# A change to a kernel

A Trainium2 kernel in raw Bass. Each change is traced through the code before it is run; then its result is given, and at the end why.

## The inputs

From the reference program:

~~~python
kernel_name = 'mk_prb_d1_jaxref_r4_e2324d'
_drawn_inputs = setup_inputs
def setup_inputs(seed: int=0):
    np.random.seed(seed)
    _w = jnp.asarray
    def _L0_attn_setup():
        import jax, jax.numpy as jnp
        import numpy as np
        import math
        N_HEADS = 16
        DIM = 256
        B, S = (2, 512)
        def _split_heads(x, n_heads):
            b, s, d = x.shape
            dh = d // n_heads
            return x.reshape(b, s, n_heads, dh).transpose(0, 2, 1, 3)
        key = jax.random.key(seed)
        ks = jax.random.split(key, 9)
        std = 0.02
        inp = {'query': jax.random.normal(ks[0], (B, S, DIM), dtype=jnp.float32), 'mask': jnp.ones((B, S), dtype=jnp.int64), 'q_w': jax.random.normal(ks[1], (DIM, DIM), dtype=jnp.float32) * std, 'q_b': jnp.zeros((DIM,), dtype=jnp.float32), 'k_w': jax.random.normal(ks[2], (DIM, DIM), dtype=jnp.float32) * std, 'k_b': jnp.zeros((DIM,), dtype=jnp.float32), 'v_w': jax.random.normal(ks[3], (DIM, DIM), dtype=jnp.float32) * std, 'v_b': jnp.zeros((DIM,), dtype=jnp.float32), 'out_w': jax.random.normal(ks[4], (DIM, DIM), dtype=jnp.float32) * std, 'out_b': jnp.zeros((DIM,), dtype=jnp.float32)}
        return inp
    _L0_attn_in = _L0_attn_setup()
    def _L0_ffn_setup():
        import jax, jax.numpy as jnp
        import numpy as np
        FP8_MAX = 448.0
        def quant_fp8(x):
            amax = jnp.max(jnp.abs(x)).astype(jnp.float32)
            scale = jnp.minimum(FP8_MAX / jnp.maximum(amax, 1e-12), FP8_MAX)
            x_fp8 = jnp.clip(x * scale, -FP8_MAX, FP8_MAX).astype(jnp.float8_e4m3fn)
            return (x_fp8, 1.0 / scale)
        key = jax.random.key(seed)
        k1, k2, k3 = jax.random.split(key, 3)
        B, S, IN, OUT = (4, 2048, 256, 256)
        input = jax.random.normal(k1, (B, S, IN), dtype=jnp.float32)
        bound = 1.0 / np.sqrt(IN)
        weight = jax.random.uniform(k2, (OUT, IN), dtype=jnp.float32, minval=-bound, maxval=bound)
        bias = jax.random.uniform(k3, (OUT,), dtype=jnp.float32, minval=-bound, maxval=bound)
        return {'input': input, 'weight': weight, 'bias': bias}
    _L0_ffn_in = _L0_ffn_setup()
    _d = {'L0_attn_query': _L0_attn_in['query'], 'L0_attn_mask': _L0_attn_in['mask'], 'L0_attn_q_w': _L0_attn_in['q_w'], 'L0_attn_q_b': _L0_attn_in['q_b'], 'L0_attn_k_w': _L0_attn_in['k_w'], 'L0_attn_k_b': _L0_attn_in['k_b'], 'L0_attn_v_w': _L0_attn_in['v_w'], 'L0_attn_v_b': _L0_attn_in['v_b'], 'L0_attn_out_w': _L0_attn_in['out_w'], 'L0_attn_out_b': _L0_attn_in['out_b'], 'L0_ffn_weight': _L0_ffn_in['weight'], 'L0_ffn_bias': _L0_ffn_in['bias']}
    _x0 = _d['L0_attn_query']
    _d['L0_attn_query'] = jax.random.normal(jax.random.fold_in(jax.random.key(seed), 1), (1, 4096, 256), dtype=_x0.dtype)
    del _x0
    return _d
def setup_inputs(seed=0):
    import zlib
    import numpy as np
    out = dict(_drawn_inputs(seed))
    spreads = {'L0_attn_q_b': (0.0, 0.8),
     'L0_attn_k_b': (0.0, 0.8),
     'L0_attn_v_b': (0.0, 0.316),
     'L0_attn_out_b': (0.0, 0.1)}
    factors = {'L0_attn_q_w': 8.0, 'L0_attn_k_w': 8.0, 'L0_attn_v_w': 8.0}
    for name, (base, spread) in spreads.items():
        noise = np.random.default_rng([zlib.crc32(name.encode()), seed]).standard_normal(out[name].shape)
        drawn = base * np.exp(spread * noise) if base else spread * noise
        out[name] = jnp.asarray(drawn.astype(out[name].dtype))
    for name, factor in factors.items():
        out[name] = (out[name] * factor).astype(out[name].dtype)
    return out
~~~

## The kernel

This version passes the check below. Parts that the changes do not touch are left out, as marked.

~~~python
from contextlib import ExitStack
import concourse.bass as bass
from concourse import mybir
ALU = mybir.AluOpType
ACT = mybir.ActivationFunctionType
AX = mybir.AxisListType
F32 = mybir.dt.float32
BF16 = mybir.dt.bfloat16
F32R = mybir.dt.float32r
I32 = mybir.dt.int32
P = 128
HEADS = 16
# ... lines 13 to 17 left out
PARTS = 2
# ... lines 19 to 21 left out
GROUPS = 2
# ... lines 23 to 30 left out
LEAD = 3
WIDE = 2
BUFS = 3
RING = 16
VCOLS = 32
def program(nc, x, wq, bq, wk, bk, wv, bv, wo, bo, wf, bf, out):
    _, S, D = x.shape
    DH = D // HEADS
    KD = D // P
    NT = S // P
    CHUNK = 512
    CT = CHUNK // P
    NCH = S // CHUNK
    QB = 4
    UQ = QB * CHUNK
    UNITS = S // UQ
    KT = S // P
    STEPS = UNITS * KT
    UT = UQ // P
# ... lines 50 to 54 left out
    ROW_LOADS = 16 * GROUPS * PARTS
    D_ROWS = (KT // 2 - 1, KT - 1)
    A_ROWS = [kt for kt in range(KT) if kt not in D_ROWS]
# ... lines 58 to 62 left out
    UE = UT4 // WIDE
    HT, HE = UNITS * UT4, UNITS * UE
    AK = CHUNK // UT
    SCALE = float(DH) ** -0.5
    UNIT = LOG2E * 2.0 ** 23
    NH1 = HEADS + 1
# ... lines 69 to 72 left out
    with ExitStack() as ctx:
        def sb(name, shape, dt=F32):
            return ctx.enter_context(nc.sbuf_tensor(name, shape, dt))
        def sem(name):
            return ctx.enter_context(nc.semaphore(name))
        x_all = sb("x_all", [P, NT, D])
        xn_all = sb("xn_all", [P, NT, D])
        ctx_all = xn_all
        v_all = sb("v_all", [P, NT, D])
        d_probs = sb("d_probs", [P, QB * CHUNK])
        w_sb = {n: sb(f"w_{n}", [P, KD, D]) for n in "of"}
# ... lines 84 to 88 left out
        bf_sb = sb("bf_sb", [P, 2, D])
        ident = sb("ident", [P, P])
        ones = sb("ones", [P, 1])
# ... lines 92 to 98 left out
        out_scale = sb("out_scale", [P, 1])
# ... lines 100 to 109 left out
        xnc = [probs[:, i * CT * D:(i + 1) * CT * D].rearrange("p (t d) -> p t d", t=CT) for i in range(2)]
        xnTc = [probs[:, (2 + i) * CT * D:(3 + i) * CT * D].rearrange("p (k c) -> p k c", k=KD) for i in range(2)]
        xnT_again = [probs[:, i * CT * D:(i + 1) * CT * D].rearrange("p (k c) -> p k c", k=KD) for i in range(4)]
        for at, i in enumerate((4, 5, 0, 1)):
            words = probs[:, 4 * CT * D + at * PART_WORDS:4 * CT * D + (at + 1) * PART_WORDS]
            parts[i] = words.rearrange("p (a c) -> p a c", a=PARTS)
        mcol = sb("mcol", [P, UT])
        mpart = sb("mpart", [P, S // CHUNK])
        neg = sb("neg", [P, P // UT, UT])
        neg_full = sb("neg_full", [P, UT])
        neg_row = sb("neg_row", [PARTS * UT, P])
        o_sb = sb("o_sb", [P, CHUNK])
        o_junk = sb("o_junk", [P, CHUNK])
        o_inf = sb("o_inf", [P, UNITS * HEADS])
        rden = sb("rden", [P, UT])
        all_ok = sb("all_ok", [P, 2])
        flag = sb("flag", [1, 1], I32)
        xq = w_sb["f"][:, :, :].rearrange("p k n -> p (k n)")
# ... lines 128 to 134 stand in the diff
        o_out = [qt[0], qt[1]]
        banks = ctx.enter_context(nc.psum_tensor("banks", [P, 8, CHUNK], F32))
        acc = banks[:, 6, :]
        misc = banks[:, 7, :]
        x_in = [sem("x_in_first"), sem("x_in_rest")]
        q_scaled = sem("q_scaled")
        w_in = {n: sem(f"w_in_{n}") for n in "qkvof"}
# ... lines 142 to 157 left out
        lo_done = sem("lo_done")
        parts_saved = [sem(f"parts_saved{i}") for i in range(6)]
        v_mm = sem("v_mm")
        v_done = sem("v_done")
        flag_ok = sem("flag_ok")
# ... lines 163 to 169 stand in the diff
        proj_done = sem("proj_done")
        y_done = sem("y_done")
        res_done = sem("res_done")
        out_ready = sem("out_ready")
        out_saved = [sem(f"out_saved{i}") for i in range(2)]
# ... lines 175 to 180 stand in the diff
                self.q_in = [sem(f"{tag}_q_in{i}") for i in range(2)]
                self.k_in = [sem(f"{tag}_k_in{i}") for i in range(2)]
                self.row_in = [sem(f"{tag}_row_in{i}") for i in range(2)]
                self.v_in = [sem(f"{tag}_v_in{i}") for i in range(2)]
                self.st_done = sem(f"{tag}_st_done")
                self.exp_done = sem(f"{tag}_exp_done")
                self.pv_done = sem(f"{tag}_pv_done")
                self.acc_free = sem(f"{tag}_acc_free")
                self.misc_full = sem(f"{tag}_misc_full")
                self.misc_free = sem(f"{tag}_misc_free")
                self.neg_ready = sem(f"{tag}_neg_ready")
                self.row_ready = sem(f"{tag}_row_ready")
                self.max_half = sem(f"{tag}_max_half")
# ... lines 194 to 199 stand in the diff
        first = Pass("a", False)
        second = Pass("b", True)
        LO_0, SAVED_0, V_0 = 4, 16, 4
        EXP_0 = 2 * HE
        PV_0 = STEPS
        ACC_0 = 1
        OUT_0 = 16
        FIRST_MAX = (3, 4)
        TURN_FIRST = 5
        def bank_of(o, par):
            return banks[:, 2 + 2 * par + o, :]
# ... lines 211 to 217 left out
        for e in range(UE):
            SUM_ORDER += [(e, i, None, None, kt) for i, kt in enumerate(A_ROWS) if exp_of(QB * i + QB - 1) == e]
# ... lines 220 to 230 left out
        out_v = out.rearrange("b s d -> (b s) d").rearrange(tok, p=P)
        block = ctx.enter_context(nc.Block())
        @block.sync
        def _(sp):
            wn = {"q": wq, "k": wk, "v": wv, "o": wo, "f": wf}
            def load_w(n):
                sp.dma_start(w_sb[n][:, :, :], wn[n].rearrange("(k p) n -> p k n", p=P)).then_inc(w_in[n], 16)
            def load_x(t0, t1, s):
                sp.dma_start(x_all[:, t0:t1, :], x_v[:, t0:t1, :]).then_inc(s, 16)
# ... lines 240 to 245 left out
            for i, b in enumerate((bq, bk)):
# ... lines 247 to 251 left out
            load_x(24, 32, x_in[1])
            load_w("f")
            load_w("o")
            for t, b in ((bo_sb, bo), (bf_sb, bf)):
                for i in range(2):
# ... lines 257 to 263 stand in the diff
                sp.sem_inc(parts_saved[i], SAVED_0)
            for c in (first, second):
                sp.sem_inc(c.exp_done, EXP_0)
                sp.sem_inc(c.pv_done, PV_0)
                sp.sem_inc(c.acc_free, ACC_0)
            def save_parts(n, cc, par, half):
                cols = bass.ds(cc * CHUNK + par * UQ, CHUNK)
                for o in range(2):
# ... lines 272 to 277 left out
                    if half == 0:
                        sp.dma_start(dram[HEADS * DH:NH1 * DH], buf[0:DH, :, :]).then_inc(saved, 16)
            def save_chunk(cc, par):
                n = cc * 2 + par
                sp.wait_ge(lo_done, n * 2 + (LO_0 + 1))
                sp.dma_start(xnT_dram[:, :, bass.ds(n * CHUNK, CHUNK)], xnTc[par][:, :, :]
                             ).then_inc(xT_saved[par], 16)
                save_parts(n, cc, par, 0)
            with sp.Fori(0, NCH // 2 - 1) as cc:
# ... lines 287 to 318 left out
            def load_rows(c, u, count):
                sp.wait_ge(c.row_ready, count)
                for i in range(PARTS):
                    for g in range(GROUPS):
                        at = g * GROUP + KROWS + i
                        sp.dma_start(q_st[at:at + 1, u * UG:(u + 1) * UG].rearrange("o (t c) -> o t c", c=P),
                                     neg_row[i * UT + g * GT:i * UT + (g + 1) * GT, :]).then_inc(c.row_in[u], 16)
# ... lines 326 to 346 left out
            def attend(c):
                if c.full:
                    load_first_head(c)
                    load_rows(c, 0, 1)
                with sp.Fori(0, HEADS) as h:
                    nxt = sp.snap(h + 1)
                    if not c.full:
                        sp.wait_ge(xq_used, h + 1)
                        half_cols = xnT_dram.rearrange("p k s -> p (k s)")
                        sp.dma_start(xq, half_cols[:, bass.ds(h * CHUNK, CHUNK)]).then_inc(xq_in, 16)
                    load_rows(c, 1, h * 2 + 2)
                    sp.wait_ge(c.st_done, h * HE + UE)
                    load_q(c, nxt, 0)
                    sp.wait_ge(c.st_done, h * HE + (exp_of(UT4 + UT4 // 2 - 1) + 1))
                    load_k(c, nxt, 0)
                    if not c.full:
                        load_rows(c, 0, h * 2 + 3)
                    sp.wait_ge(c.st_done, h * HE + HE)
                    load_k(c, nxt, 1)
                    load_q(c, nxt, 1)
                    if c.full:
                        load_rows(c, 0, h * 2 + 3)
# ... lines 369 to 387 stand in the diff
            def constant(ins):
                count[0] += 1
                ins.then_inc(consts, 1)
                pool.wait_ge(consts, count[0])
            constant(pool.memset(ident[:, :], 0.0))
            constant(pool.affine_select(out=ident[:, :], in_=ident[:, :], compare_op=ALU.not_equal, fill=1.0, base=0,
# ... lines 394 to 398 left out
            constant(pool.memset(ones[:, :], 1.0))
            constant(pool.memset(zeros[:, :], 0.0))
            constant(pool.memset(neg[:, :, :], 0.0))
            def stage_chunk(n, par):
                pool.tensor_copy(xnc[par][:, :, :], xn_all[:, bass.ds(n * CT, CT), :]).then_inc(xnc_ready, 1)
            pool.wait_ge(xn_ready, 1)
            stage_chunk(1, 1)
            with pool.Fori(0, NCH // 2 - 1) as cc:
# ... lines 407 to 415 left out
            def attend(c):
                with pool.Fori(0, HEADS) as h:
                    for half in range(2):
# ... lines 419 to 421 left out
                        pool.tensor_copy(v_st[:, rows, 0:DH].rearrange("p (c i) d -> p c i d", i=CT),
                                         src[:, :, :, bass.ds(h * DH, DH)]).then_inc(c.v_in[half], 1)
            attend(first)
            pool.wait_ge(flag_ready, 1)
# ... lines 426 to 430 left out
        def _(act):
# ... lines 432 to 434 left out
            def copy_turned(n, par, save_count):
                for k in range(KD):
# ... lines 437 to 439 left out
                    act.activation(xnTc[par][:, k, :], banks[:, k, :], ACT.Copy).then_inc(xT_ready, 1)
# ... lines 441 to 447 left out
            act.wait_ge(w_in["q"], 16)
            act.activation(w_sb["q"][:, :, :], w_sb["q"][:, :, :], ACT.Copy, scale=SCALE * UNIT).then_inc(q_scaled, 1)
            copy_turned(0, 0, SAVED_0)
            act.wait_ge(bias_in, 16 * 8)
            act.activation(qk_bias[:, 0, :], qk_bias[:, 0, :], ACT.Copy, scale=SCALE * UNIT).then_inc(q_scaled, 1)
# ... lines 453 to 466 left out
            act.activation(table_pad[:, :], ones[:, :], ACT.Exp)
# ... lines 468 to 472 left out
            def attend(c):
                def exps(h, e):
                    tile = e * WIDE
                    at = tile % RING * CHUNK
                    act.wait_ge(c.st_done, h * HE + (e + 1))
                    used = max(ring_user(i) for i in range(tile, tile + WIDE))
                    act.wait_ge(c.pv_done, h * STEPS + (PV_0 + used + 1))
                    bank = WIDE * (e % BUFS)
                    act.activation(probs[:, at:at + WIDE * CHUNK].rearrange("p (t c) -> p t c", t=WIDE),
                                   banks[:, bank:bank + WIDE, :], ACT.Exp, scale=1.0 / UNIT).then_inc(c.exp_done, 1)
                if c.full:
                    with act.Fori(0, HEADS) as h:
                        for e in range(HE):
                            exps(h, e)
                else:
# ... lines 488 to 496 stand in the diff
                attend(second)
# ... lines 498 to 509 stand in the diff
            def link(ins):
                links[0] += 1
                ins.then_inc(ln_chain, 1)
                dve.wait_ge(ln_chain, links[0])
            def make_scale(i):
# ... lines 515 to 517 left out
                link(dve.tensor_scalar(s, r, FP8_MAX, FP8_MAX, ALU.mult, ALU.min))
                link(dve.reciprocal(inv, s))
            def quantise(dst, src, s, step):
                y, c, r = (t[:, :] for t in qt)
                step(dve.tensor_scalar(y, src, s, None, ALU.mult))
                step(dve.tensor_scalar(c.bitcast(I32), y.bitcast(I32), EXPONENT_BITS, None, ALU.bitwise_and))
                step(dve.tensor_scalar(c, c, FP8_MIN_NORMAL, ROUND_TO_3_BITS, ALU.max, ALU.mult))
                step(dve.tensor_tensor(r, y, c, ALU.add))
# ... lines 526 to 533 left out
            def row_stats(g):
                done[0] = 0
                for i in range(8):
                    last = dve.bn_stats(stats[:, i, :], x_all[:, bass.ds(g * 8 + i, 1), :].rearrange("p o d -> p (o d)"))
                ln_step(g, last)
            def normalise_rows(g):
# ... lines 540 to 548 left out
                dve.scalar_tensor_tensor(out=ln[:, 0, :], in0=ln[:, 4, :], scalar=0.25, in1=ln[:, 3, :],
                                         op0=ALU.mult, op1=ALU.add).then_inc(var_ready, 1)
# ... lines 551 to 556 left out
                for i in range(8):
                    tile = bass.ds(g * 8 + i, 1)
                    last = dve.tensor_scalar(xn_all[:, tile, :], x_all[:, tile, :], ln[:, 5, i:i + 1],
                                             ln[:, 4, i:i + 1], ALU.subtract, ALU.mult)
                    if i == CT - 1 and isinstance(g, int) and g == 0:
                        last.then_inc(xn_first, 1)
                last.then_inc(xn_ready, 1)
                assert done[0] == LN_LINKS
            def remainders(n, par, half, outputs=(0, 1)):
                for o in outputs:
                    buf = parts[buffer_of(o, par, n - NCH if half else None)]
                    dve.wait_ge(hi_done, n * 2 + (o + 1))
                    dve.scalar_tensor_tensor(out=buf[:, 1, :].bitcast(F32R), in0=bank_of(o, par),
                                             scalar=qk_bias[:, o, half:half + 1], in1=buf[:, 0, :],
                                             op0=ALU.add, op1=ALU.subtract).then_inc(lo_done, 1)
            def values(n):
                for b in range(2):
                    dve.wait_ge(v_mm, n * 2 + (b + 1))
                    dve.tensor_tensor(v_all[:, bass.ds(n * CT + 2 * b, 2), :],
                                      banks[:, 6 + b, :].rearrange("p (t d) -> p t d", t=2), bv_sb[:, :, :],
                                      ALU.add).then_inc(v_done, 1)
# ... lines 578 to 592 left out
            wf_flat = w_sb["f"][:, :, :].rearrange("p k n -> p (k n)")
# ... lines 594 to 596 left out
            def largest():
                dve.wait_ge(w_in["f"], 16)
# ... lines 599 to 601 left out
            def quantise_weight():
                dve.wait_ge(lo_done, LO_0 + 4 * NCH)
                quantise(w8T[:, :, :].rearrange("p k n -> p (k n)"), wf_flat, fscale[:, 1, 2:3], link
                         ).then_inc(xq_used, 1)
                dve.wait_ge(xq_used, 1)
            QUANT_STEPS = 6
# ... lines 608 to 616 stand in the diff
                def maxima(job0, link0):
                    if c.full:
                        with dve.Fori(0, UT) as i:
                            for kb in range(S // CHUNK):
                                dve.wait_ge(c.misc_full, i * (S // CHUNK) + (job0 + kb + 1))
                                dve.tensor_reduce(mpart[:, kb:kb + 1], misc, AX.X, ALU.max).then_inc(c.misc_free, 1)
                            dve.wait_ge(c.misc_free, i * (S // CHUNK) + (job0 + S // CHUNK))
                            chain(dve.tensor_reduce(mcol[:, bass.ds(i, 1)], mpart[:, :], AX.X, ALU.max),
                                  i + (link0 + 1))
                        link0 = link0 + UT
                    else:
                        some_maxima(job0)
                        dve.wait_ge(c.misc_free, job0 + c.max_jobs)
                    minus_maxima(job0 + c.max_jobs, link0)
                def some_maxima(job):
                    dve.wait_ge(c.misc_full, job + 1)
                    dve.tensor_reduce(mcol[:, :], misc.rearrange("p (t k) -> p t k", t=UT), AX.X, ALU.max
                                      ).then_inc(c.misc_free, 1)
# ... lines 635 to 637 left out
                def negate(link0):
                    above = 0.0 if c.full else HEADROOM * UNIT
# ... lines 640 to 642 left out
                def to_rows(job):
# ... lines 644 to 647 left out
                    dve.sem_inc(c.misc_free, 1)
# ... lines 649 to 658 left out
                def d_exponentials(h, u, d, half, job):
# ... lines 660 to 663 left out
                    if d or half:
                        dve.wait_ge(c.d_ready, h * (UNITS * len(D_ROWS) * 2) + done)
                    for i in range(2):
                        dve.wait_ge(c.misc_full, job + (i + 1))
                        dve.tensor_scalar(words[:, i * CHUNK:(i + 1) * CHUNK], misc, -EXP_BIAS, EXP_BIAS,
                                          ALU.max, ALU.add).then_inc(c.misc_free, 1)
                    dve.wait_ge(c.misc_free, job + 2)
# ... lines 671 to 678 left out
                    dve.scalar_tensor_tensor(out=result, in0=bits[:, :], scalar=POLY[0], in1=bits[:, :],
                                             op0=ALU.add, op1=ALU.mult).then_inc(c.d_chain, 1)
                    for j in (1, 2):
                        dve.wait_ge(c.d_chain, steps + (2 + j))
                        dve.scalar_tensor_tensor(out=result, in0=result, scalar=POLY[j], in1=bits[:, :],
                                                 op0=ALU.add, op1=ALU.mult).then_inc(c.d_chain, 1)
                    dve.wait_ge(c.d_chain, steps + D_STEPS)
                    dve.scalar_tensor_tensor(out=result, in0=result, scalar=POLY[3], in1=powers[:, :],
                                             op0=ALU.add, op1=ALU.mult).then_inc(c.d_ready, 1)
                def normalise(h, u, link0):
# ... lines 689 to 691 left out
                    for cc in range(NCH // 2):
                        tiles = slice(cc * CT, (cc + 1) * CT)
                        last = dve.tensor_tensor(dst[:, cc, u, :, bass.ds(h * DH, DH)], sums[:, tiles, 0:DH],
                                                 rden[:, tiles].unsqueeze(2).to_broadcast([P, CT, DH]), ALU.mult)
                    last.then_inc(c.chain, 1)
                if not c.full:
                    for n in range(NCH):
                        if n == TURN_FIRST:
                            dve.wait_ge(c.misc_free, c.max_jobs)
# ... lines 701 to 720 left out
                with dve.Fori(0, HEADS) as h:
# ... lines 722 to 728 left out
                    take_sums(h, 0, lk + MAX_LINKS)
                    normalise(h, 0, lk + (MAX_LINKS + SUM_LINKS - 2))
# ... lines 731 to 735 left out
                    lk = lk + (MAX_LINKS + SUM_LINKS)
                    maxima(job + QB * len(D_ROWS), lk)
                    if not c.full:
# ... lines 739 to 743 left out
                            dve.wait_ge(quant_chain, h * QUANT_STEPS + qn[0])
                        quantise(x8T[:, :, :].rearrange("p k s -> p (k s)")[:, bass.ds(h * CHUNK, CHUNK)], xq,
                                 fscale[:, 0, 2:3], qstep).then_inc(xq_used, 1)
                        two = x_all[:, bass.ds(h * 2, 2), :]
                        qstep(dve.tensor_tensor(two, two, bo_sb[:, :, :], ALU.add))
# ... lines 749 to 782 stand in the diff
            for n in "kv":
                pe.wait_ge(w_in[n], 16)
            def turn(n, par):
                pe.wait_ge(xnc_ready, n)
                turn_tiles(xnc[par])
            def turn_tiles(src):
                for k in range(KD):
                    for j in range(CT):
                        last = pe.transpose(banks[:, k, j * P:(j + 1) * P], src[:, j, k * P:(k + 1) * P],
                                            ident[:, :])
                    last.then_inc(turned, 1)
            def chunk_columns(xT, o):
                return xT.rearrange("f (i j p) -> f j i p", i=CT, j=QB) if o == 0 else xT
            def project(n, par, half, xT, outputs=(0, 1)):
                for o in outputs:
                    pe.wait_ge(lo_done, n * 2 + (LO_0 - 4 + o + 1))
                    for k in range(KD):
                        last = pe.matmul(bank_of(o, par),
                                         w_sb["qk"[o]][:, k, half * P:(half + 1) * P],
                                         chunk_columns(xT[:, k, :], o), start=(k == 0), stop=(k == KD - 1))
                    last.then_inc(qk_done, 1)
            def project_v(n, par):
                for b in range(2):
                    pe.wait_ge(v_done, n * 2 + (V_0 - 2 + b + 1))
                    for j in range(2):
                        for k in range(KD):
                            t = 2 * b + j
                            last = pe.matmul(banks[:, 6 + b, j * D:(j + 1) * D],
                                             xnTc[par][:, k, t * P:(t + 1) * P], w_sb["v"][:, k, :],
                                             start=(k == 0), stop=(k == KD - 1))
                    last.then_inc(v_mm, 1)
# ... lines 814 to 827 left out
            def attend(c):
                def misc_job(job, ready):
                    if ready:
                        pe.wait_ge(c.misc_free, job)
                def max_part(u, g, job, count, ready=True):
# ... lines 833 to 837 left out
                    for t in range(GT):
                        at, to = u * UG + t * P, (g * GT + t) * AK
                        last = pe.matmul(misc[:, to:to + AK], q_top[rows, at:at + P], k_top[rows, 0:AK],
                                         start=True, stop=True)
                    last.then_inc(c.misc_full if g == GROUPS - 1 else c.max_half, 1)
                def all_max_jobs(u, job0, loads, first_unit=False):
                    for s in (c.q_in[u], *c.k_in):
                        pe.wait_ge(s, loads)
                    for i in range(UT):
                        g, t = divmod(i, GT)
                        rows, at = slice(g * GROUP, g * GROUP + KROWS), u * UG + t * P
                        for kb in range(S // CHUNK):
                            if i or kb or not first_unit:
                                pe.wait_ge(c.misc_free, job0 + (i * (S // CHUNK) + kb))
                            pe.matmul(misc, q_mm[rows, at:at + P], k_mm[rows, kb * CHUNK:(kb + 1) * CHUNK],
                                      start=True, stop=True).then_inc(c.misc_full, 1)
                def turn_maxima(job, count):
                    misc_job(job, True)
                    pe.wait_ge(c.neg_ready, count)
                    pe.transpose(misc[:, 0:P], neg[:, :, :].rearrange("p a t -> p (a t)"), ident[:, :]).then_inc(c.misc_full, 1)
                def scores(h, e, before_unit=None):
                    nxt, e = divmod(e, HE)
                    u, r0 = e // UE, e % UE * WIDE
                    if r0 == 0:
                        if before_unit:
                            before_unit(u, nxt)
                        pe.wait_ge(c.row_in[u], h * ROW_LOADS + ROW_LOADS * (1 + nxt))
                        pe.wait_ge(c.q_in[u], h * LOADS + LOADS * (1 + nxt))
                    pe.wait_ge(c.exp_done, h * HE + (EXP_0 + nxt * HE + e - BUFS + 1))
                    for r in range(r0, r0 + WIDE):
                        i, qb = divmod(r, QB)
                        if u == 0 and r % (UT4 // 2) == 0:
                            pe.wait_ge(c.k_in[r // (UT4 // 2)], h * LOADS + LOADS * (1 + nxt))
                        last = score_tile(banks[:, WIDE * (e % BUFS) + r - r0, :], A_ROWS[i], u, qb)
                    last.then_inc(c.st_done, 1)
# ... lines 873 to 877 left out
                def d_scores(h, u, d, qb, job):
                    pe.wait_ge(c.misc_free, job)
                    if u == 0 and qb == 0:
                        pe.wait_ge(c.k_in[D_ROWS[d] // (KT // 2)], h * LOADS + LOADS)
                    score_tile(misc, D_ROWS[d], u, qb).then_inc(c.misc_full, 1)
                def weighted_sum(h, u, n):
# ... lines 884 to 889 left out
                    if d is None:
                        pe.wait_ge(c.exp_done, h * HE + (EXP_0 + u * UE + exp_of(QB * i + QB - 1) + 1))
                        for qb in range(QB):
                            at = (u * UT4 + QB * i + qb) % RING * CHUNK
                            last = pe.matmul(banks[VCOLS * qb:VCOLS * (qb + 1), 6, :], v_st[:, kt, :],
                                             probs[:, at:at + CHUNK], start=first_one, stop=last_one,
                                             tile_position=(0, VCOLS * qb))
                    else:
                        cols = slice(half * (CHUNK // 2), (half + 1) * (CHUNK // 2))
                        pe.wait_ge(c.d_ready, h * (UNITS * len(D_ROWS) * 2) + (u * len(D_ROWS) + d + 1) * 2)
                        for qb in range(QB):
                            last = pe.matmul(banks[VCOLS * qb:VCOLS * (qb + 1), 6, cols], v_st[:, kt, :],
                                             d_probs[:, qb * CHUNK:(qb + 1) * CHUNK][:, cols], start=False,
                                             stop=False, tile_position=(0, VCOLS * qb))
                    if half != 0:
                        last.then_inc(c.pv_done, 1)
                if c.full:
                    all_max_jobs(0, 0, LOADS, True)
                    pe.wait_ge(c.misc_free, c.max_jobs)
# ... lines 909 to 923 left out
                JOB0 = c.max_jobs + 1
                for e in range(LEAD):
                    if e in (1, 2) and not c.full:
                        pe.wait_ge(lo_done, LO_0 + 4 * NCH - 2 * (2 - e))
                    scores(0, e)
                def one_head(h):
                    D_JOBS = QB * len(D_ROWS)
                    job_of = [h * c.head_jobs + (JOB0 + u * c.unit_jobs) for u in range(UNITS)]
                    jobs = {}
                    for u in range(UNITS):
                        for d, slots in enumerate(D_SLOTS):
                            for qb, e in enumerate(slots):
                                jobs[u * UE + e] = (
                                    lambda u=u, d=d, qb=qb: d_scores(h, u, d, qb, job_of[u] + (QB * d + qb)))
                        if not c.full:
                            for g, e in enumerate(MAX_SLOTS):
                                jobs[u * UE + e] = lambda u=u, g=g: max_part(1 - u, g, job_of[u] + D_JOBS, h * 2 + (2 + u))
                            jobs[u * UE + MAX_TURN] = (
                                lambda u=u: turn_maxima(job_of[u] + (D_JOBS + c.max_jobs), h * 2 + (2 + u)))
                    def maximum_first(u, nxt):
                        j0 = job_of[1 - u] + D_JOBS
# ... lines 945 to 951 stand in the diff
                            pe.wait_ge(c.k_in[0], h * LOADS + LOADS * (1 + u))
                        if e in jobs:
                            jobs[e]()
                        for n, entry in enumerate(SUM_ORDER):
                            if entry[0] == e % UE:
                                weighted_sum(h, u, n)
                if c.full:
                    with pe.Fori(0, HEADS) as h:
                        one_head(h)
# ... lines 961 to 1004 stand in the diff
    import numpy as _np
    import concourse.bacc as _bacc
    from concourse import mybir as _mybir
    from concourse.bass_utils import run_bass_kernel_spmd as _run
# ... lines 1009 to 1022 left out
~~~

## The check

Each version is built for the chip and then run in the instruction-level simulator with its race detector on. The run must end, and the outputs must be finite and agree with the reference within bounds. A version can fail by a data race, a semaphore race, a deadlock, NaN or inf, wrong values, a read of memory that it has not written, or a refusal by the build. The simulator fills memory that was never written with NaN and refuses most reads of bytes that still belong to an earlier tile.

## Change 1, to the kernel above

~~~diff
--- before.py
+++ after.py
@@ -128,7 +128,6 @@
         qt = [sb("qt0", [P, CHUNK]), sb("qt1", [P, CHUNK]), o_junk]
         x8T = sb("x8T", [P, KD, S], BF16)
         w8T = sb("w8T", [P, KD, D], BF16)
-        cx = xnc[0]
         ctxT = xnTc[0]
         y_sb = [parts[2 + i][:, 0, :].bitcast(BF16)[:, 0:CHUNK] for i in range(2)]
         res = [o_sb, o_junk]
@@ -163,7 +162,6 @@
         flag_sum = sem("flag_sum")
         flag_ready = sem("flag_ready")
         pass2_end = sem("pass2_end")
-        cx_ready = sem("cx_ready")
         c_turned = sem("c_turned")
         cT_ready = sem("cT_ready")
         ffn_done = sem("ffn_done")
@@ -175,6 +173,9 @@
         xq_in = sem("xq_in")
         xq_used = sem("xq_used")
         quant_chain = sem("quant_chain")
+        GROUPS_OUT = NT // CT
+        OUT_ORDER = [g for u in range(UNITS) for g in range(GROUPS_OUT) if g % UNITS == u]
+        FLAG_AT = 5
         class Pass:
             def __init__(self, tag, full):
                 self.full = full
@@ -194,6 +195,11 @@
                 self.chain = sem(f"{tag}_chain")
                 self.d_chain = sem(f"{tag}_d_chain")
                 self.d_ready = sem(f"{tag}_d_ready")
+                self.max_links = 2 + full * UT
+                self.sum_links = 2 if full else 3
+                self.head_links = UNITS * (self.max_links + self.sum_links)
+                self.sums_written = [HEADS * self.head_links + self.max_links
+                                     - (UNITS - 1 - u) * (self.max_links + self.sum_links) for u in range(UNITS)]
                 self.max_jobs = UT * (S // CHUNK) if full else 1
                 self.unit_jobs = QB * len(D_ROWS) + self.max_jobs + 1
                 self.head_jobs = UNITS * self.unit_jobs
@@ -257,7 +263,7 @@
                     sp.dma_start(t[:, i, :], b.partition_broadcast(P)).then_inc(bias_in, 16)
             for s, n in ((lo_done, LO_0), (v_done, V_0),
                          (y_done, 2), (res_done, 2), (out_ready, 2),
-                         (out_saved[0], OUT_0), (out_saved[1], OUT_0), (c_turned, 1),
+                         (out_saved[0], OUT_0), (out_saved[1], OUT_0),
                          (xT_saved[0], SAVED_0), (xT_saved[1], SAVED_0)):
                 sp.sem_inc(s, n)
             for i in range(6):
@@ -369,19 +375,23 @@
                 for u in range(2):
                     sp.wait_ge(c.q_in[u], LOADS * NH1)
                     sp.wait_ge(c.k_in[u], LOADS * NH1)
+            def outputs(again):
+                for i, g in enumerate(OUT_ORDER):
+                    n = again * GROUPS_OUT + i
+                    for b in range(2):
+                        sp.wait_ge(out_ready, n * 2 + (b + 1 + 2))
+                        sp.dma_start(out_v[:, g * CT + 2 * b:g * CT + 2 * b + 2, :],
+                                     o_out[b][:, :].rearrange("p (t d) -> p t d", t=2)).then_inc(out_saved[b], 16)
+                for b in range(2):
+                    sp.wait_ge(out_saved[b], OUT_0 + 16 * (again + 1) * GROUPS_OUT)
             attend(first)
+            outputs(0)
             sp.wait_ge(flag_ready, 1)
             ok = sp.value_load(flag[0:1, 0:1], min_val=0, max_val=P)
             with sp.If(ok < P):
                 attend(second)
                 sp.wait_ge(pass2_end, 3)
-            with sp.Fori(0, NT // 4) as g:
-                for b in range(2):
-                    sp.wait_ge(out_ready, g * 2 + (b + 1 + 2))
-                    sp.dma_start(out_v[:, bass.ds(g * 4 + 2 * b, 2), :],
-                                 o_out[b][:, :].rearrange("p (t d) -> p t d", t=2)).then_inc(out_saved[b], 16)
-            for b in range(2):
-                sp.wait_ge(out_saved[b], OUT_0 + 16 * (NT // 4))
+                outputs(1)
         @block.gpsimd
         def _(pool):
             count = [0]
@@ -488,9 +498,17 @@
                     for h in range(HEADS):
                         for e in range(HE):
                             exps(h, e)
-                for e in range(LEAD):
-                    exps(HEADS, e)
+                if c.full:
+                    for e in range(LEAD):
+                        exps(HEADS, e)
+            def outputs(again):
+                for i in range(GROUPS_OUT):
+                    n = again * GROUPS_OUT + i
+                    for b in range(2):
+                        act.wait_ge(c_turned, n + 1)
+                        act.activation(ctxT[:, b, :], banks[:, b, :], ACT.Copy).then_inc(cT_ready, 1)
             attend(first)
+            outputs(0)
             act.wait_ge(flag_ready, 1)
             ok = act.value_load(flag[0:1, 0:1], min_val=0, max_val=P)
             with act.If(ok < P):
@@ -498,12 +516,7 @@
                 act.wait_ge(second.exp_done, EXP_0 + HEADS * HE + LEAD)
                 act.sem_inc(pass2_end, 1)
                 act.wait_ge(pass2_end, 3)
-            with act.Fori(0, NT // 4) as g:
-                act.wait_ge(c_turned, g + 1)
-                act.activation(cx[:, :, :], ctx_all[:, bass.ds(g * 4, 4), :], ACT.Copy).then_inc(cx_ready, 1)
-                for b in range(2):
-                    act.wait_ge(c_turned, g + 2)
-                    act.activation(ctxT[:, b, :], banks[:, b, :], ACT.Copy).then_inc(cT_ready, 1)
+                outputs(1)
         @block.vector
         def _(dve):
             links = [0]
@@ -608,9 +621,7 @@
             D_STEPS = 5
             qn = [0]
             def attend(c):
-                MAX_LINKS = 2 + c.full * UT
-                SUM_LINKS = 2 if c.full else 3
-                HEAD_LINKS = 2 * (MAX_LINKS + SUM_LINKS)
+                MAX_LINKS, SUM_LINKS, HEAD_LINKS = c.max_links, c.sum_links, c.head_links
                 def chain(ins, count):
                     ins.then_inc(c.chain, 1)
                     dve.wait_ge(c.chain, count)
@@ -749,34 +760,42 @@
                     take_sums(h, 1, lk + MAX_LINKS)
                     normalise(h, 1, lk + (MAX_LINKS + SUM_LINKS - 2))
                 dve.wait_ge(c.chain, HEADS * HEAD_LINKS + MAX_LINKS)
+            def outputs(again):
+                for i, g in enumerate(OUT_ORDER):
+                    n = again * GROUPS_OUT + i
+                    for b in range(2):
+                        dve.wait_ge(out_ready, n * 2 + (b + 1))
+                        dve.wait_ge(ffn_done, n * 2 + (b + 1))
+                        dve.scalar_tensor_tensor(out=y_sb[b], in0=banks[:, 4 + b, :], scalar=out_scale[:, 0:1],
+                                                 in1=bf_sb[:, :, :].rearrange("p t d -> p (t d)"), op0=ALU.mult,
+                                                 op1=ALU.add).then_inc(y_done, 1)
+                    for b in range(2):
+                        dve.wait_ge(proj_done, n * 2 + (b + 1))
+                        dve.tensor_tensor(res[b][:, :].rearrange("p (t d) -> p t d", t=2),
+                                          banks[:, 2 + b, :].rearrange("p (t d) -> p t d", t=2),
+                                          x_all[:, g * CT + 2 * b:g * CT + 2 * b + 2, :], ALU.add).then_inc(res_done, 1)
+                        dve.wait_ge(res_done, n * 2 + (b + 1 + 2))
+                        dve.wait_ge(y_done, n * 2 + (2 + 2))
+                        dve.wait_ge(out_saved[b], n * 16 + OUT_0)
+                        dve.tensor_tensor(o_out[b][:, :], res[b][:, :], y_sb[b], ALU.add).then_inc(out_ready, 1)
+                    if not again and i == FLAG_AT:
+                        dve.wait_ge(flag_sum, 1)
+                        dve.tensor_copy(flag[0:1, 0:1], misc[0:1, 0:1]).then_inc(flag_ready, 1)
             attend(first)
             link(dve.tensor_reduce(all_ok[:, 0:1], o_inf[:, :], AX.X, ALU.add))
             dve.tensor_scalar(all_ok[:, 1:2], all_ok[:, 0:1], 0.0, None, ALU.is_equal).then_inc(flag_ok, 1)
-            dve.wait_ge(flag_sum, 1)
-            dve.tensor_copy(flag[0:1, 0:1], misc[0:1, 0:1]).then_inc(flag_ready, 1)
+            outputs(0)
             dve.wait_ge(flag_ready, 1)
             ok = dve.value_load(flag[0:1, 0:1], min_val=0, max_val=P)
             with dve.If(ok < P):
+                dve.wait_ge(c_turned, GROUPS_OUT)
+                for b in range(2):
+                    dve.wait_ge(out_saved[b], OUT_0 + 16 * GROUPS_OUT)
                 attend(second)
                 dve.wait_ge(second.misc_free, HEADS * second.head_jobs + second.max_jobs + 1)
                 dve.sem_inc(pass2_end, 1)
                 dve.wait_ge(pass2_end, 3)
-            with dve.Fori(0, NT // 4) as g:
-                for b in range(2):
-                    dve.wait_ge(out_ready, g * 2 + (b + 1))
-                    dve.wait_ge(ffn_done, g * 2 + (b + 1))
-                    dve.scalar_tensor_tensor(out=y_sb[b], in0=banks[:, 4 + b, :], scalar=out_scale[:, 0:1],
-                                             in1=bf_sb[:, :, :].rearrange("p t d -> p (t d)"), op0=ALU.mult,
-                                             op1=ALU.add).then_inc(y_done, 1)
-                for b in range(2):
-                    dve.wait_ge(proj_done, g * 2 + (b + 1))
-                    dve.tensor_tensor(res[b][:, :].rearrange("p (t d) -> p t d", t=2),
-                                      banks[:, 2 + b, :].rearrange("p (t d) -> p t d", t=2),
-                                      x_all[:, bass.ds(g * 4 + 2 * b, 2), :], ALU.add).then_inc(res_done, 1)
-                    dve.wait_ge(res_done, g * 2 + (b + 1 + 2))
-                    dve.wait_ge(y_done, g * 2 + (2 + 2))
-                    dve.wait_ge(out_saved[b], g * 16 + OUT_0)
-                    dve.tensor_tensor(o_out[b][:, :], res[b][:, :], y_sb[b], ALU.add).then_inc(out_ready, 1)
+                outputs(1)
         @block.tensor
         def _(pe):
             pe.wait_ge(consts, 9)
@@ -945,7 +964,8 @@
                         all_max_jobs(u, j0, h * LOADS + LOADS * (1 + nxt))
                         turn_maxima(j0 + c.max_jobs, h * 2 + (2 if u else 3))
                     for e in range(HE):
-                        scores(h, e + LEAD, maximum_first if c.full else None)
+                        if c.full or h < HEADS - 1 or e + LEAD < HE:
+                            scores(h, e + LEAD, maximum_first if c.full else None)
                         u = e // UE
                         if not c.full and e % UE == MAX_SLOTS[0]:
                             pe.wait_ge(c.q_in[1 - u], h * LOADS + LOADS * (1 + u))
@@ -961,44 +981,56 @@
                 else:
                     for h in range(HEADS):
                         one_head(h)
-                pe.wait_ge(c.exp_done, EXP_0 + HEADS * HE + LEAD)
+                pe.wait_ge(c.exp_done, EXP_0 + HEADS * HE + c.full * LEAD)
+            def outputs(c, again):
+                for i, g in enumerate(OUT_ORDER):
+                    n, u = again * GROUPS_OUT + i, g % UNITS
+                    if not again and i == FLAG_AT:
+                        pe.wait_ge(c.misc_free, HEADS * c.head_jobs + c.max_jobs + 1)
+                        pe.wait_ge(flag_ok, 1)
+                        pe.matmul(misc[0:1, 0:1], all_ok[:, 1:2], ones[:, :], start=True, stop=True).then_inc(flag_sum, 1)
+                    if i % (GROUPS_OUT // UNITS) == 0:
+                        pe.wait_ge(c.chain, c.sums_written[u])
+                    for b in range(2):
+                        if n:
+                            pe.wait_ge(cT_ready, n * 2 - 1 + b)
+                        for j in range(2):
+                            for k in range(KD):
+                                last = pe.transpose(banks[:, b, (2 * k + j) * P:(2 * k + j + 1) * P],
+                                                    ctx_all[:, g * CT + 2 * b + j, k * P:(k + 1) * P], ident[:, :])
+                    last.then_inc(c_turned, 1)
+                    for b in range(2):
+                        pe.wait_ge(y_done, n * 2 + (b + 1))
+                        for j in range(2):
+                            for k in range(KD):
+                                tile = (g * CT + 2 * b + j) * P
+                                last = pe.matmul(banks[:, 4 + b, j * D:(j + 1) * D], x8T[:, k, tile:tile + P],
+                                                 w8T[:, k, :], start=(k == 0), stop=(k == KD - 1))
+                        last.then_inc(ffn_done, 1)
+                    for b in range(2):
+                        pe.wait_ge(cT_ready, n * 2 + (b + 1))
+                        pe.wait_ge(res_done, n * 2 + (b + 1))
+                        for j in range(2):
+                            for k in range(KD):
+                                last = pe.matmul(banks[:, 2 + b, j * D:(j + 1) * D],
+                                                 ctxT[:, b, (2 * k + j) * P:(2 * k + j + 1) * P], w_sb["o"][:, k, :],
+                                                 start=(k == 0), stop=(k == KD - 1))
+                        last.then_inc(proj_done, 1)
+            pe.wait_ge(w_in["o"], 16)
             attend(first)
-            pe.wait_ge(first.misc_free, HEADS * first.head_jobs + first.max_jobs + 1)
-            pe.wait_ge(flag_ok, 1)
-            pe.matmul(misc[0:1, 0:1], all_ok[:, 1:2], ones[:, :], start=True, stop=True).then_inc(flag_sum, 1)
+            pe.wait_ge(xq_used, HEADS + 1)
+            outputs(first, 0)
             pe.wait_ge(flag_ready, 1)
             ok = pe.value_load(flag[0:1, 0:1], min_val=0, max_val=P)
             with pe.If(ok < P):
+                pe.wait_ge(y_done, 2 + 2 * GROUPS_OUT)
+                pe.wait_ge(res_done, 2 + 2 * GROUPS_OUT)
+                pe.wait_ge(cT_ready, 2 * GROUPS_OUT)
                 attend(second)
                 pe.wait_ge(second.misc_free, HEADS * second.head_jobs + second.max_jobs + 1)
                 pe.sem_inc(pass2_end, 1)
                 pe.wait_ge(pass2_end, 3)
-            pe.wait_ge(w_in["o"], 16)
-            with pe.Fori(0, NT // 4) as g:
-                pe.wait_ge(cx_ready, g + 1)
-                for b in range(2):
-                    for j in range(2):
-                        for k in range(KD):
-                            last = pe.transpose(banks[:, b, (2 * k + j) * P:(2 * k + j + 1) * P],
-                                                cx[:, 2 * b + j, k * P:(k + 1) * P], ident[:, :])
-                last.then_inc(c_turned, 1)
-                for b in range(2):
-                    pe.wait_ge(y_done, g * 2 + (b + 1))
-                    for j in range(2):
-                        for k in range(KD):
-                            last = pe.matmul(banks[:, 4 + b, j * D:(j + 1) * D],
-                                             x8T[:, k, bass.ds(g * (4 * P) + (2 * b + j) * P, P)], w8T[:, k, :],
-                                             start=(k == 0), stop=(k == KD - 1))
-                    last.then_inc(ffn_done, 1)
-                for b in range(2):
-                    pe.wait_ge(cT_ready, g * 2 + (b + 1))
-                    pe.wait_ge(res_done, g * 2 + (b + 1))
-                    for j in range(2):
-                        for k in range(KD):
-                            last = pe.matmul(banks[:, 2 + b, j * D:(j + 1) * D],
-                                             ctxT[:, b, (2 * k + j) * P:(2 * k + j + 1) * P], w_sb["o"][:, k, :],
-                                             start=(k == 0), stop=(k == KD - 1))
-                    last.then_inc(proj_done, 1)
+                outputs(second, 1)
 _INS = ["L0_attn_query", "L0_attn_q_w", "L0_attn_q_b", "L0_attn_k_w", "L0_attn_k_b", "L0_attn_v_w", "L0_attn_v_b",
         "L0_attn_out_w", "L0_attn_out_b", "L0_ffn_weight", "L0_ffn_bias"]
 def kernel(**inputs):
~~~

### Trace

1. Hunks in order.
 - Setup: `cx` and `cx_ready` go; `GROUPS_OUT`, `OUT_ORDER` and `FLAG_AT` arrive; `Pass` gains link counts; the initial `c_turned` increment is removed.
 - Sync: stores of `o_out` become `outputs(0)`, before the flag, and `outputs(1)` inside the `If`.
 - ACT: the three exponentials of head 16 are dropped when not full; the copy to `cx` goes and `ctxT` copies remain.
 - DVE: the output loop is unrolled in `OUT_ORDER`; the flag copy moves behind i = 5; waits precede `attend(second)`.
 - PE: the last three `scores` of the partial pass go, and the `exp_done` total shrinks; transposes read `ctx_all`; the flag matmul moves to i = 5; new waits use `c.chain`, `xq_used` and `cT_ready`.

2. Constants. S = 4096 gives NT = 32, CT = 4, NCH = 8, UQ = 2048, UNITS = 2 and GROUPS_OUT = 8. `OUT_ORDER` is 0,2,4,6,1,3,5,7. Every group appears once, so all 32 tiles are stored, two per DMA.

3. Do the dropped scores starve anyone? Before the heads PE makes LEAD = 3 `st_done` increments. Heads 0 to 14 make HE each, and head 15 makes HE - 3, for a total of 16*HE. The largest sync wait is `h * HE + HE` at h = 15, also 16*HE. ACT's last wait is `15*HE + HE`. ACT then makes 16*HE `exp_done` increments, and PE waits `EXP_0 + HEADS * HE + c.full * LEAD`, which with full = 0 is exactly that. The max and turn jobs of head 15 stay in the e loop outside the new `if`, so `row_ready` 33 for `load_rows(c, 0, h * 2 + 3)` is still produced. Nobody hangs.

4. What did the dropped scores wait for? `scores(15, HE)` waited for `row_in[0]`, `q_in[0]` and `k_in[0]` of head 16. Sync still waits for `q_in` and `k_in` at `LOADS * NH1`, but the printed lines show no wait for the last `row_in[0]`. Those DMAs write rows of `q_st` and read `neg_row`. `outputs(0)` names neither. Only `attend(second)` would rewrite them, and it runs only with `ok < P`. If the fallback runs, this pair may be unordered; on the ordinary route nothing conflicts. Whether the drawn data keeps `ok` at P cannot be computed from the printed lines; the pass is plainly meant as a fallback for overflow. This stays a residual risk.

5. Is `ctx_all` complete when PE reads it? Pass 1 has `max_links` 2, `sum_links` 3 and `head_links` 10. `sums_written` is [160 + 2 - 5, 162] = [157, 162]. DVE ends with `HEADS * HEAD_LINKS + MAX_LINKS` = 162, after `normalise(h, 1, ...)`. Going back from it, unit 1 of head 15 adds two links of maxima and three of sums, so `normalise(15, 0)`'s `last.then_inc(c.chain, 1)` makes 157. The visible `lk = lk + (MAX_LINKS + SUM_LINKS)` agrees. The Trainium skill's TensorEngine page calls DVE's queue strict FIFO, and the increment sits on the last write. PE waits 157 at i = 0 and 162 at i = 4.

6. Does unit 0 really hold the even groups? `normalise` writes `dst[:, cc, u, ...]`, and chunks are numbered `n = cc * 2 + par` with column `cc * CHUNK + par * UQ`. Unit 0 is thus chunks 0,2,4,6. While DVE still writes tiles 4..7, 12..15 and so on for unit 1, PE reads tiles 0..3, 8..11, 16..19 and 24..27. These are disjoint bytes.

7. New operand: `pe.transpose(banks[...], ctx_all[...], ident)`. `ctx_all` is `xn_all`, F32 by `sb`'s default, [128,128] per slice; `ident` is F32 and `banks` F32. `turn_maxima` transposes the F32 `neg` with the same identity, so dtype and memory are legal. Columns (2k+j)*128 for j, k in 0..1 cover 0, 128, 256 and 384, thus all 512 columns of the bank. ACT copies all 512, so no word of `ctxT` is left unwritten.

8. Banks 0 and 1 across trips. At n = 0 the wait is skipped, and their last readers were exponentials, closed by the `exp_done` wait. At n = 1 PE waits `cT_ready` 1 then 2; at n = 4, 7 then 8; at n = 7, 13 then 14. ACT raises 2n+1 and 2n+2 in trip n, so each bank has been read first. ACT waits `c_turned` n + 1. With the initial increment gone, trip 0 needs 1, which is the true first completion. For `ctxT` reuse, trip n's transposes follow projection n - 1 on PE, and the PSUM page states that MATMULs complete in program order. The same order covers `probs`, whose columns 2048..3071 are `ctxT`: the weighted sums that read them are finished by `c_turned` 1.

9. Banks 2 to 5. Feed-forward waits `y_done` 2n + b + 1 with seed 2: trip 0 passes, trip 1 needs 3 and 4, trip 7 needs 15 and 16, each made by the preceding trip's read. Projection on banks 2 and 3 has the same numbers with `res_done`. DVE waits `ffn_done` and `proj_done` at 2n + b + 1. No engine meets another in a bank. Bank 6 may still be read by the last sums, but output work never writes it.

10. `x8T` used to be protected by the flag chain. PE now waits `xq_used >= HEADS + 1` = 17. `quantise_weight` contributes one and 16 heads one each, attached to quantise's final instruction. It closes for `w8T` too. `w_sb["o"]` has the earlier `w_in["o"]` wait, with its DMA issued before the saving loop.

11. Scratch: `o_out` is `qt[0..1]`, used by quantise. DVE writes it only after `ffn_done`, hence after `xq_used` 17. `res` is `o_sb`/`o_junk`; DVE's last reads of those are behind the 162 wait. `y_sb` lies in `parts[2..3]`, whose allocation is left out; its writer and size are unchanged.

12. Stores. Sync waits `out_ready` 2n + b + 3: 3, 4 on trip 0; 11, 12 on trip 4; 17, 18 on trip 7. DVE gives exactly these. DVE overwrites only after `out_saved[b] >= 16n + 16`: seed on trip 0, 128 on trip 7. Only one DMA per semaphore is in flight, which answers the DMA page's warning about shared counts. Sync ends at 16 + 128 = 144.

13. Flag cycle? At i = 5 PE waits `misc_free` total and `flag_ok`; DVE raised both before `outputs(0)`. PE then makes `flag_sum`, continues with trip 5, and DVE, after finishing trip 5, waits `flag_sum` and copies bank 7 into `flag`. PE's later trips never touch bank 7. ACT and sync finish their outputs before waiting `flag_ready`, so nobody holds up the other. Pool merely reads the flag sooner.

14. Forecast: the riskiest new access is PE reading `ctx_all` during the last unit's normalisation, closed by `pe.wait_ge(c.chain, c.sums_written[u])` and disjoint tiles. The printed counts all meet on the ordinary route. Left over are the unobserved final row load if the fallback runs, and unseen aliases. A pass is expected.

Verdict before the run: it passes the check (chance of passing: 82 in 100).

### Result

The version failed with a semaphore race.

~~~text
SemaphoreRace: The program ends on core 0 but no engine of the core is ordered after these semaphore increments. Wait for each on core 0 before the program ends (a plain Pool drain also waits for Pool's own DMAs):
  semaphore $157 a_row_in0: SP (I-323) (incremented it to 1040), SP (I-324) (incremented it to 1056), SP (I-325) (incremented it to 1072), SP (I-326) (incremented it to 1088)
~~~

## Trying a fix

Step 4 found the missing wait but judged the ordinary route safe. `a_row_in0` is `first.row_in[0]`; 1040 to 1088 are the four increments of its seventeenth load, since `ROW_LOADS * NH1` is 64 * 17 = 1088. Sync must await that total beside `q_in` and `k_in`.

~~~diff
--- before.py
+++ after.py
@@ -376,4 +376,5 @@
                     sp.wait_ge(c.q_in[u], LOADS * NH1)
                     sp.wait_ge(c.k_in[u], LOADS * NH1)
+                sp.wait_ge(c.row_in[0], ROW_LOADS * NH1)
             def outputs(again):
                 for i, g in enumerate(OUT_ORDER):
~~~

Sync issued all 17 loads itself, so the wait for 1088 is reachable and covers the four increments. `row_in[1]` ends at 1024, which PE's last unit already awaits. The wait also precedes the stores on which DVE's entry to `attend(second)` depends. In the full pass the same total holds. The new count matches the message exactly; the remaining risk is wrong values that this end-of-program report hid. Chance of passing: 88 in 100.

The patched version passed the check.

The run confirms that the wait for 1088 closes the reported race; the patched version was not run on a chip. It cures the fault by waiting for the transfers' real completion, and the whole change stays. Sync's first output store now waits for the unused rows; the same wait at the end of PE's `attend` would be another place. The first pass's opening load lies in left-out lines, so the count of seventeen leans on the message.

## Why change 1 failed

The rule comes from the message: some engine must be ordered after every DMA's semaphore increment before the program ends.

Before the change, PE called `scores(15, HE)`, where nxt is 1 and u is 0, so `pe.wait_ge(c.row_in[u], h * ROW_LOADS + ROW_LOADS * (1 + nxt))` covered the last load. The guard `if c.full or h < HEADS - 1 or e + LEAD < HE:` skips it.

Whether a chip is harmed is unclear. On the ordinary route no printed line reads those rows again; in the fallback, `attend(second)` reloads `q_st` and likely could meet them.

The trace in hindsight. Step 4 reached the exact place: "the printed lines show no wait for the last `row_in[0]`". It then asked only whether later memory accesses collide, and treated an increment that nobody waits for as harmless on the ordinary route. Step 3 counted `st_done`, `exp_done` and `row_ready`, but not the total of `row_in[0]`. Step 14 therefore ranked a certain failure of the check as a leftover tied to the fallback.

Step 13's remark that Pool "merely reads the flag sooner" holds only against the engines that finish their outputs first. Against the version before the change it is later, since `flag_ready` now comes after DVE's trip 5.

The fallback risk of step 4 is absent from the patched version. Sync waits for the rows before its first output store, and DVE waits on `out_saved` before `attend(second)`, which also orders the reuse of `neg_row`.

To carry over. When a change skips the last trips of a prefetching loop, list every wait inside the skipped call and check that some engine is ordered, before the program ends, after every DMA's semaphore increment still made for the unused trip. For a DMA issued by sync, a wait for its final count does this. Absence of a later reader does not satisfy this checker.
